# A change to a kernel

A Trainium2 kernel in raw Bass. Each change is traced through the code before it is run; then its result is given, and at the end why.

## The inputs

From the reference program:

~~~python
kernel_name = 'mk_recurrent_d1_jaxref_r4_8e75fa'
~~~

The reference program's inputs, by name, type and shape:

~~~text
L0_attn_x: float32 [8, 1024, 256]
L0_attn_Wq: float32 [256, 256]
L0_attn_Wk: float32 [256, 256]
L0_attn_Wv: float32 [256, 256]
L0_attn_Wo: float32 [256, 256]
L0_attn_rel_emb: float32 [32, 16]
L0_ffn_router_weight: float32 [8, 256]
L0_ffn_gate_up_proj: float32 [8, 512, 256]
L0_ffn_down_proj: float32 [8, 256, 256]
~~~

## The kernel

This version passes the check below. Parts that the changes do not touch are left out, as marked.

~~~python
# ... lines 1 to 5 stand in the diff
BF16 = mybir.dt.bfloat16
I32 = mybir.dt.int32
U32 = mybir.dt.uint32
ALU = mybir.AluOpType
ACT = mybir.ActivationFunctionType
AX = mybir.AxisListType
P = 128
B, S, D = 8, 1024, 256
H, HD = 16, 16
G = 4
NG = H // G
T = S // P
NT = B * T
KD = D // P
E, F = 8, 256
NU = B * NG
EPS = 1e-5
BIG = 1.0e30
LOWEST = -3.0e38
NBUCKET = 32
NREL = 2 * P + P
QCAP = B * S
# ... lines 28 to 33 left out
KROWS = NTERM * HD
MROWS = 3
# ... lines 36 to 42 stand in the diff
            return ctx.enter_context(nc.sbuf_tensor("a_" + name, shape, dt))
        def sem(name):
            return ctx.enter_context(nc.semaphore("a_" + name))
        ps = ctx.enter_context(nc.psum_tensor("a_ps", [P, 8, 512], F32))
        xb = sb("xb", [P, 2, T, D])
# ... lines 48 to 54 stand in the diff
        rev = sb("rev", [P, T, E])
        eoff = sb("eoff", [P, T, E])
# ... lines 57 to 78 left out
        slot = sb("slot", [P, 2, 2 * T], U32)
        dl = sb("dl", [P, 2, T])
# ... lines 81 to 88 left out
        tiles = sb("tiles", [1, E])
# ... lines 90 to 94 left out
        x_loaded = [sem(f"x_loaded{n}") for n in range(2)]
        cst_loaded = sem("cst_loaded")
        dve = sem("dve")
        passed = sem("passed")
# ... lines 99 to 131 left out
        block = ctx.enter_context(nc.Block())
        @block.sync
        def _(sp):
            for dst, name in ((wr, "wr"), (ident, "ident"), (lowerf, "lower"),
                              (rev, "rev"), (eoff, "eoff"), (fone, "fone")):
                sp.dma_start(dst[:], cst[name]).then_inc(cst_loaded, 16)
            sp.dma_start(rel[0:NBUCKET, :], cst["rel"]).then_inc(cst_loaded, 16)
            def load(blk, j):
                sp.dma_start(xb[:, j], x[bass.ds(blk * S, S), :].rearrange("(t p) d -> p t d", p=P)
                             ).then_inc(x_loaded[j], 16)
            def store(blk, j):
                sp.wait_ge(xT_ready, blk * 4 + 4)
                sp.dma_start(xT_dram[bass.ds(blk, 1)].rearrange("o p k s -> (o p) k s"),
                             xT[:, j]).then_inc(xT_stored[j], 16)
                sp.wait_ge(slot_ready, blk + 1)
                sp.dma_start(slots_dram[bass.ds(blk, 1)].rearrange("o p s -> (o p) s"),
                             slot[:, j]).then_inc(slot_stored[j], 16)
                sp.dma_start(dl_dram[bass.ds(blk, 1)].rearrange("o p s -> (o p) s"),
                             dl[:, j]).then_inc(slot_stored[j], 16)
            load(0, 0)
            load(1, 1)
            sp.wait_ge(f_ready, 1)
            sp.dma_start(fvec_dram.rearrange("(h c) r -> h c r", c=2), fsb[:]).then_inc(f_stored, 16)
            sp.wait_ge(zero_ready, 1)
# ... lines 156 to 163 stand in the diff
                             ).then_inc(f_stored, 16)
            sp.wait_ge(f_stored, 16)
            with sp.Fori(0, B // 2 - 1) as i:
# ... lines 167 to 209 left out
        def _(act):
            def root(blk):
                act.wait_ge(var_ready, blk + 1)
                nc.scalar.activation(sd[:], var[:], ACT.Sqrt).then_inc(sd_ready, 1)
            root(0)
            def block_(i, j, last):
                blk = i * 2 + j
                if not isinstance(i, int) or i:
                    act.wait_ge(xT_stored[j], i * 16)
                for c in range(4):
                    act.wait_ge(xnT_psum, blk * 4 + c + 1)
                    nc.scalar.copy(xT[:, j, :, c * 256:(c + 1) * 256],
                                   ps[:, c % 2, :].rearrange("p (k s) -> p k s", k=KD)
                                   ).then_inc(xT_ready, 1)
                    if c == 2 and not last:
                        root(blk + 1)
            pairs(act, block_)
# ... lines 227 to 352 left out
        def _(pe):
# ... lines 354 to 358 left out
            def block_(i, j):
# ... lines 360 to 378 left out
                ins.then_inc(lg_psum, 1)
# ... lines 380 to 392 left out
            M.matmul(ps[:, 3, 0:E], ones[:], acum[:, T, :], start=True, stop=True).then_inc(cnt_psum, 1)
def phase_b(nc, cst, ffn, att, frow_dram, xs, ys, tab):
    U = 4
    with ExitStack() as ctx:
        def sb(name, shape, dt=F32):
            return ctx.enter_context(nc.sbuf_tensor("b_" + name, shape, dt))
        def sem(name):
# ... lines 400 to 406 stand in the diff
        ga = sb("ga", [P, 2, F])
        h = sb("h", [P, 2, F])
        hT = sb("hT", [P, 2, KD, P])
        y = sb("y", [P, 2, D])
        x_loaded = [sem(f"x_loaded{n}") for n in range(U)]
# ... lines 412 to 414 left out
        th_ready = sem("th_ready")
# ... lines 416 to 432 left out
        block = ctx.enter_context(nc.Block())
        @block.sync
        def _(sp):
            def body(i, j):
                t = i * U + j
                if not fixed(t) or t >= U:
                    sp.wait_ge(xT_psum, t - U + 1)
                row = nc.sync.value_load(tab[0:1, 0, bass.ds(t, 1)], min_val=0, max_val=NROW - P)
                sp.dma_start(xt[:, j, :], xs[bass.ds(row, P), :]).then_inc(x_loaded[j], 16)
            skewed = (frow_dram.rearrange("n p r -> n (p r)")[:, P - 1:P - 1 + P * (NREL - 1)]
                      .rearrange("n (p r) -> n p r", p=P))
# ... lines 444 to 457 stand in the diff
        def _(pool):
            def body(i, j):
                t = i * U + j
                pool.wait_ge(y_ready, t + 1)
                pool.dma_start(ys[bass.ds(t * P, P), :], y[:, j % 2, :]).then_inc(y_stored[j % 2], 16)
            loop(pool, body)
            for n in range(2):
                pool.wait_ge(y_stored[n], 16 * (NX // 2))
# ... lines 466 to 472 stand in the diff
                if not fixed(t) or t >= 2:
                    pe.wait_ge(xT_ready, t - 1)
                for k in range(KD):
                    ins = M.transpose(xt_ps[:, j % 2, k * P:(k + 1) * P], xt[:, j, k * P:(k + 1) * P], ident[:])
                ins.then_inc(xT_psum, 1)
            def gate_up(t, j, e):
# ... lines 479 to 481 left out
                for k in range(KD):
                    ins = M.matmul(gu_ps[:, j % 2, :], xT[:, j % 2, k, :],
                                   wgu[:, bass.ds(e, 1), k, :].rearrange("p o n -> p (o n)"),
                                   start=(k == 0), stop=(k == KD - 1))
                ins.then_inc(gu_psum, 1)
            def transpose_h(t, j):
# ... lines 488 to 492 left out
                ins.then_inc(hT_psum, 1)
# ... lines 494 to 504 left out
            def body(i, j):
                t = i * U + j
                if not fixed(t) or t < NX - 1:
                    transpose_x(i, j + 1)
                gate_up(t, j, expert(t))
                if not fixed(t) or t >= 1:
                    transpose_h(t - 1, (j - 1) % U)
                if not fixed(t) or t >= 2:
                    down(t - 2, (j - 2) % U, expert(t - 2))
# ... lines 514 to 526 left out
            def tanh(t, j):
                act.wait_ge(gu_psum, t + 1)
                if not fixed(t) or t >= 2:
                    act.wait_ge(ga_ready, t - 1)
                nc.scalar.activation(th[:, j % 2, :], gu_ps[:, j % 2, 0:F], ACT.Tanh,
                                     scale=0.5).then_inc(th_ready, 1)
# ... lines 533 to 538 left out
            def body(i, j):
                t = i * U + j
                if not fixed(t) or t < NX - 1:
                    copy_x(t + 1, (j + 1) % U)
                tanh(t, j)
                if not fixed(t) or t >= 1:
                    copy_h(t - 1, (j - 1) % U)
# ... lines 546 to 549 left out
        def _(v):
            V = nc.vector
            def swiglu(t, j):
                v.wait_ge(th_ready, t + 1)
                V.scalar_tensor_tensor(out=ga[:, j % 2, :], in0=th[:, j % 2, :], scalar=1.0,
                                       in1=gu_ps[:, j % 2, 0:F], op0=ALU.add, op1=ALU.mult).then_inc(ga_ready, 1)
# ... lines 556 to 558 left out
                V.tensor_tensor(h[:, j % 2, :], gu_ps[:, j % 2, F:2 * F], ga[:, j % 2, :],
                                ALU.mult).then_inc(h_ready, 1)
            def copy_y(i, jj):
# ... lines 562 to 565 left out
                V.tensor_copy(y[:, j % 2, :], y_ps[:, j % 2, 0:D]).then_inc(y_ready, 1)
            def body(i, j):
                t = i * U + j
                swiglu(t, j)
                if not fixed(t) or t >= 2:
                    copy_y(i, j - 2)
# ... lines 572 to 578 stand in the diff
        def sem(name):
            return ctx.enter_context(nc.semaphore("c_" + name))
        ps = ctx.enter_context(nc.psum_tensor("c_ps", [P, 8, 512], F32))
        NS = 3
        st_ps = [ps[:, n, :] for n in range(NS)]
        o_ps = ps[:, 3:5].rearrange("p b n -> p (b n)")
# ... lines 585 to 592 stand in the diff
        kst = sb("kst", [P, NG, G, S], BF16)
        vst = sb("vst", [P, NG, T, G, 2 * HD])
# ... lines 595 to 601 stand in the diff
        mx = sb("mx", [P, G * T])
        mpart = [sb(f"mpart{n}", [G * T, P], BF16) for n in range(3)]
        mr = sb("mr", [G * T, P])
        prob = sb("prob", [P, PS, S])
# ... lines 606 to 611 stand in the diff
        passed = sem("passed")
        x_loaded = sem("x_loaded")
# ... lines 614 to 635 left out
        o_ready = sem("o_ready")
        rs_ready = sem("rs_ready")
# ... lines 638 to 643 stand in the diff
            for qt in range(T):
# ... lines 645 to 676 left out
        PROJ_AT = (19, 29, 44, 50)
# ... lines 678 to 683 stand in the diff
            fixed = isinstance(u, int)
            todo = []
            if not fixed or -1 <= u < NU - 1:
                todo += [*zip(MAX_AT, MAXI), (MT_AT, ("mT",))]
            if not fixed or -2 <= u < NU - 2:
# ... lines 689 to 691 left out
            if fixed and u < 0:
                late = [("ring", it) for _, it in todo if it not in QKT + PROJ]
                early = [("ring", it) for _, it in todo if it in QKT + PROJ]
                split = [("p1", c) for c in range(2)] if u > START else []
# ... lines 696 to 731 left out
        def steps(u):
            r = 0
            for st in plan_of(u):
                if st[0] == "ring":
                    st = (*st, r)
                    r += 1
                yield st
        def later(u, n):
            return not isinstance(u, int) or u >= n
        block = ctx.enter_context(nc.Block())
        @block.sync
        def _(sp):
# ... lines 744 to 748 left out
            def load_stacks(u, j):
                for n, ready in enumerate((p0_ready, p1_ready, p2_ready)):
                    sp.wait_ge(ready, u * 2 + 2)
                    sp.dma_start(part_dram[n], part[n][:]).then_inc(part_stored, 16)
                sp.wait_ge(part_stored, u * 48 + 48)
                half = G * HD * S
                for stack, terms, at in ((qst, QTERM, 0), (kst, KTERM, half)):
                    t = 0
                    while t < NTERM:
# ... lines 758 to 761 left out
                        src = bass.AP(tensor=part_dram.tensor, offset=terms[t] * 2 * half + at,
                                      ap=[[step * 2 * half, n], [G * S, HD], [1, G * S]])
                        sp.dma_start(stack[t * HD:(t + n) * HD, j % NG].rearrange("p h s -> p (h s)"),
                                     src).then_inc(stack_loaded[j % 2], 16)
# ... lines 766 to 771 left out
            def store(u, j, b):
                sp.wait_ge(cn_ready, u + 1)
# ... lines 774 to 779 stand in the diff
                    store(u - 1, (j - 1) % NG, i if j else i - 1)
                if QKT[0] in items:
# ... lines 782 to 792 stand in the diff
        @block.tensor
        def _(pe):
            M = nc.tensor
# ... lines 796 to 812 left out
            def proj(i, j, p, bank):
                if p == 0 and j % NG == 0:
                    pe.wait_ge(x_loaded, (i + j // NG) * 16 + 16)
# ... lines 816 to 858 left out
            def back(u):
# ... lines 860 to 862 left out
                ins.then_inc(o_ready, 1)
            def body(u, i, j):
                for st in steps(u):
# ... lines 866 to 873 left out
                    elif st[0] == "ring":
# ... lines 875 to 881 left out
                        elif it[0] == "mT":
# ... lines 883 to 889 stand in the diff
        @block.vector
        def _(v):
            V = nc.vector
# ... lines 893 to 899 stand in the diff
                out = mp[:].rearrange("p (h q) n -> p h q n", h=G)[:, h0:h0 + per, qt, :]
                if kind == "near":
# ... lines 902 to 904 left out
                    else:
                        v.sem_inc(passed, 1)
                    for h in range(per):
                        ins = V.tensor_tensor_reduce(
                            out=bank[:, h, keys - wn:keys], in0=bank[:, h, keys - wn:keys],
                            in1=biasT[:, (j % NG) * G + h0 + h, 2 * P - wn:2 * P],
                            scale=1.0, scalar=LOWEST, op0=ALU.add, op1=ALU.max,
# ... lines 912 to 914 left out
                ins.then_inc(max_done, 1)
# ... lines 916 to 945 left out
            def body(u, i, j):
                for st in steps(u):
                    if st[0] == "piece" and st[2][2] == 0:
                        add_bias(u, j, st[1], *st[2][:2])
                    elif st[0] == "norm":
                        norm(u - 1, i, j - 1)
                    elif st[0] == "ring" and st[1][0] not in ("proj", "qkT"):
                        it, r = st[1:]
                        v.wait_ge(ring_full, ring_no(u, r) + 1)
                        if it[0] == "mT":
                            mT(u + 1, ring[bank_no(u, r)])
                        else:
                            maxi(u + 1, j + 1, it, ring[bank_no(u, r)])
# ... lines 959 to 961 left out
        def _(act):
            def proj(u, j, p, bank):
# ... lines 964 to 966 left out
                nc.scalar.copy(qkf[:, at, :], src[:, :, 0:w]).then_inc(qkf_ready, 1)
                nc.scalar.copy(vst[:, j % NG, at, :, 0:HD],
                               src[:, :, w:w + G * HD].rearrange("p t (h z) -> p t h z", z=HD)).then_inc(v_ready, 1)
            def qkT(u, c, bank):
# ... lines 971 to 973 left out
                nc.scalar.copy(part[0][:, at], bank).then_inc(p0_ready, 1)
                nc.scalar.copy(rest[:, at], bank).then_inc(flat_ready, 1)
# ... lines 976 to 979 left out
            def piece(u, q, kt, h, c, e):
                if h == 0 and c == 0 and (later(u, 1) or kt >= 2):
# ... lines 982 to 984 left out
                else:
# ... lines 986 to 996 stand in the diff
                        copy_o(u - 1)
                    elif st[0] == "p1":
                        second(u + 2, st[1])
                    elif st[0] == "ring" and st[1][0] in ("proj", "qkT"):
                        it, r = st[1:]
                        act.wait_ge(ring_full, ring_no(u, r) + 1)
                        if it[0] == "proj":
# ... lines 1004 to 1017 stand in the diff
                for c in range(2):
                    at = slice(4 * c, 4 * c + 4)
                    pool.wait_ge(qkf_ready, u * 4 + (2 * c + 2))
                    if later(u, 1) or c:
                        pool.wait_ge(qk_ready, u * 2 + c)
                    nc.gpsimd.tensor_tensor(ra[:], qkf[:, at, :], cos[:, at, :], ALU.mult).then_inc(rope_step, 1)
                    for o in range(2):
                        to, of = slice(o * wh, (o + 1) * wh), slice((1 - o) * wh, (2 - o) * wh)
                        nc.gpsimd.tensor_tensor(halves(rb[:])[:, :, :, to], halves(qkf[:, at, :])[:, :, :, of],
# ... lines 1027 to 1032 stand in the diff
                    nc.gpsimd.tensor_tensor(rest[:, at], rest[:, at], part[0][:, at],
                                            ALU.subtract).then_inc(rest_ready, 1)
                for c in range(2):
                    at = slice(c * 512, (c + 1) * 512)
# ... lines 1037 to 1216 stand in the diff
    xT_dram = nc.dram_tensor("xT", [B, P, KD, S], F32, kind="Internal").ap()
    slots_dram = nc.dram_tensor("slots", [B, P, 2 * T], U32, kind="Internal").ap()
    dl_dram = nc.dram_tensor("logit_diff", [B, P, T], F32, kind="Internal").ap()
# ... lines 1220 to 1225 stand in the diff
        unused = ctx.enter_context(nc.sbuf_tensor("unused", [P, E], F32))
        with ExitStack() as to_c:
            att = ahead(nc, to_c, "att_", {
                "ident": [P, P],
                "wqkv": [P, KD, NG, 3 * G * HD],
                "cos": [P, T, 2 * G * HD],
                "sin": [P, T, 2 * G * HD],
                "bias": [P, 2 * H, 2 * P],
            })
            with ExitStack() as to_b:
# ... lines 1236 to 1243 stand in the diff
    f32 = np.float32
    inv = (f32(1.0) / np.power(f32(10000.0), np.arange(0, HD, 2, dtype=f32) / f32(HD))).astype(f32)
    ang = np.outer(np.arange(S, dtype=f32), inv).astype(f32)
    cos, sin = np.cos(ang), np.sin(ang)
    c16 = np.concatenate([cos, cos], 1)
    s16 = np.concatenate([-sin, sin], 1)
    scale = f32(1.0 / math.sqrt(HD))
# ... lines 1251 to 1307 left out
~~~

## The check

Each version is built for the chip and then run in the instruction-level simulator with its race detector on. The run must end, and the outputs must be finite and agree with the reference within bounds. A version can fail by a data race, a semaphore race, a deadlock, NaN or inf, wrong values, a read of memory that it has not written, or a refusal by the build. The simulator fills memory that was never written with NaN and refuses most reads of bytes that still belong to an earlier tile.

## Change 1, to the kernel above

~~~diff
--- before.py
+++ after.py
@@ -1,5 +1,4 @@
 from contextlib import ExitStack
-from types import SimpleNamespace
 import concourse.bass as bass
 from concourse import mybir
 F32 = mybir.dt.float32
@@ -36,7 +35,7 @@
 def ahead(nc, ctx, prefix, shapes):
     tensors = {name: ctx.enter_context(nc.sbuf_tensor(prefix + name, shape, F32))
                for name, shape in shapes.items()}
-    return SimpleNamespace(loaded=ctx.enter_context(nc.semaphore(prefix + "loaded")), **tensors)
+    return {"loaded": ctx.enter_context(nc.semaphore(prefix + "loaded")), **tensors}
 def phase_a(nc, x, cst, ffn, att, xs, xT_dram, slots_dram, dl_dram, fvec_dram, frow_dram, tab, unused):
     with ExitStack() as ctx:
         def sb(name, shape, dt=F32):
@@ -48,7 +47,7 @@
         xn = sb("xn", [P, 2, T, D])
         xT = sb("xT", [P, 2, KD, S])
         wr = sb("wr", [P, KD, E])
-        ident = att.ident
+        ident = att["ident"]
         lowerf = sb("lowerf", [P, P])
         lower = sb("lower", [P, P], BF16)
         ones = sb("ones", [P, P], BF16)
@@ -156,8 +155,8 @@
             for e in range(E):
                 sp.dma_start(xs[DUMMY + e * P:DUMMY + (e + 1) * P, :], zero[:]).then_inc(dummy_done, 16)
             def for_later(blk):
-                sp.dma_start(ffn.wgu[:, bass.ds(blk, 1)], cst["wgu"][:, bass.ds(blk, 1)]).then_inc(ffn.loaded, 16)
-                sp.dma_start(ffn.wd[:, bass.ds(blk, 1)], cst["wd"][:, bass.ds(blk, 1)]).then_inc(ffn.loaded, 16)
+                sp.dma_start(ffn["wgu"][:, bass.ds(blk, 1)], cst["wgu"][:, bass.ds(blk, 1)]).then_inc(ffn["loaded"], 16)
+                sp.dma_start(ffn["wd"][:, bass.ds(blk, 1)], cst["wd"][:, bass.ds(blk, 1)]).then_inc(ffn["loaded"], 16)
                 share = 2 * H // B
                 sp.dma_start(frow_dram[bass.ds(blk * share, share)],
                              fvec_dram[bass.ds(blk * share, share), :].unsqueeze(1).to_broadcast([share, P, NREL])
@@ -400,7 +399,7 @@
             return ctx.enter_context(nc.semaphore("b_" + name))
         ps = ctx.enter_context(nc.psum_tensor("b_ps", [P, 8, 512], F32))
         xt_ps, gu_ps, ht_ps, y_ps = (ps[:, 2 * n:2 * n + 2] for n in range(4))
-        wgu, wd, ident = ffn.wgu, ffn.wd, att.ident
+        wgu, wd, ident = ffn["wgu"], ffn["wd"], att["ident"]
         xt = sb("xt", [P, U, D])
         xT = sb("xT", [P, 2, KD, P])
         th = sb("th", [P, 2, F])
@@ -444,14 +443,14 @@
             assert NX // U - 2 == 2 * H
             for j in range(U):
                 body(0, j)
-            for dst, name in ((att.wqkv, "wqkv"), (att.cos, "cos"), (att.sin, "sin")):
-                sp.dma_start(dst[:], cst[name]).then_inc(att.loaded, 16)
+            for dst, name in ((att["wqkv"], "wqkv"), (att["cos"], "cos"), (att["sin"], "sin")):
+                sp.dma_start(dst[:], cst[name]).then_inc(att["loaded"], 16)
             with sp.Fori(1, NX // U - 1) as i:
                 for j in range(U):
                     body(i, j)
-                sp.dma_start(att.bias[:, bass.ds(i - 1, 1), :].rearrange("p o r -> p (o r)"),
+                sp.dma_start(att["bias"][:, bass.ds(i - 1, 1), :].rearrange("p o r -> p (o r)"),
                              skewed[bass.ds(i - 1, 1), :, 0:2 * P].rearrange("o p r -> (o p) r")
-                             ).then_inc(att.loaded, 16)
+                             ).then_inc(att["loaded"], 16)
             for j in range(U):
                 body(NX // U - 1, j)
         @block.gpsimd
@@ -466,7 +465,7 @@
         @block.tensor
         def _(pe):
             M = nc.tensor
-            pe.wait_ge(ffn.loaded, 16 * 2 * E)
+            pe.wait_ge(ffn["loaded"], 16 * 2 * E)
             def transpose_x(i, jj):
                 t, j = i * U + jj, jj % U
                 pe.wait_ge(x_loaded[j], (i + jj // U) * 16 + 16)
@@ -572,7 +571,7 @@
             loop(v, body)
             copy_y(NX // U, -2)
             copy_y(NX // U, -1)
-def phase_c(nc, att, xT_dram, part_dram, ctx_dram):
+def phase_c(nc, att, xT_dram, part_dram, ctx_dram, slots_dram, dl_dram, unused, ys, gate_dram):
     with ExitStack() as ctx:
         def sb(name, shape, dt=F32):
             return ctx.enter_context(nc.sbuf_tensor("c_" + name, shape, dt))
@@ -585,8 +584,8 @@
         NR = 3
         ring = [ps[:, 5 + n, :] for n in range(NR)]
         PS = 2 * G
-        ident, wqkv, cos, sin = att.ident, att.wqkv, att.cos, att.sin
-        tables = att.bias[:].rearrange("p (h c) r -> p h c r", c=2)
+        ident, wqkv, cos, sin = att["ident"], att["wqkv"], att["cos"], att["sin"]
+        tables = att["bias"][:].rearrange("p (h c) r -> p h c r", c=2)
         bias, biasT = tables[:, :, 0], tables[:, :, 1]
         xT = sb("xT", [P, KD, S])
         qst = sb("qst", [P, NG, G, S], BF16)
@@ -595,7 +594,7 @@
         qkf = sb("qkf", [P, T, 2 * G * HD])
         ra = sb("ra", [P, T // 2, 2 * G * HD])
         rb = sb("rb", [P, T // 2, 2 * G * HD])
-        qk = sb("qk", [P, T, 2 * G * HD])
+        qk = qkf
         part = [sb(f"part{n}", [P, S], BF16) for n in range(3)]
         rest = sb("rest", [P, S])
         mp = sb("mp", [P, G * T, 3])
@@ -606,6 +605,20 @@
         oT = sb("oT", [P, S])
         rs = sb("rs", [P, T * G])
         cn = sb("cn", [P, 2, T, G * HD])
+        TU = NT // NU
+        slot = sb("slot", [P, B, 2 * T], U32)
+        yf = sb("yf", [P, B, 2 * T])
+        yg = sb("yg", [P, B, 2 * T])
+        dl = sb("dl", [P, B, T])
+        ex = sb("ex", [P, B, T])
+        w1 = sb("w1", [P, B, T])
+        w2 = sb("w2", [P, B, T])
+        yrow = sb("yrow", [P, NU, 2, TU])
+        yw = sb("yw", [P, NU, 2, TU])
+        row_now = sb("row_now", [P, 2, TU], U32)
+        w_now = sb("w_now", [P, 2, TU])
+        y = sb("y", [P, 2, TU, D])
+        z = sb("z", [P, TU, D])
         kones = sem("kones")
         vones = sem("vones")
         mp_set = sem("mp_set")
@@ -638,6 +651,17 @@
         cn_ready = sem("cn_ready")
         cn_stored = [sem(f"cn_stored{n}") for n in range(2)]
         NW = 3 + 2 * H
+        tab_loaded = sem("tab_loaded")
+        w_step = sem("w_step")
+        y_step = sem("y_step")
+        yrow_ready = sem("yrow_ready")
+        now_ready = sem("now_ready")
+        y_loaded = sem("y_loaded")
+        z_step = sem("z_step")
+        z_ready = sem("z_ready")
+        th_ready = sem("th_ready")
+        g_ready = sem("g_ready")
+        g_stored = sem("g_stored")
         NSTACK = 6
         def max_items():
             out = []
@@ -678,6 +702,7 @@
         MT_AT = 55
         P1_AT = 18
         END_AT = (2, 5, 6)
+        GATE_AT = 50
         START = -3
         assert len(MAX_AT) == NMAX
         def plan(u):
@@ -774,6 +799,8 @@
                 sp.dma_start(ctx_dram[bass.ds(b * S, S), j * G * HD:(j + 1) * G * HD]
                              .rearrange("(t p) d -> p t d", p=P), cn[:, j % 2]).then_inc(cn_stored[j % 2], 16)
             load_x(0)
+            sp.dma_start(slot[:], slots_dram.rearrange("b p s -> p b s")).then_inc(tab_loaded, 16)
+            sp.dma_start(dl[:], dl_dram.rearrange("b p s -> p b s")).then_inc(tab_loaded, 16)
             def body(u, i, j):
                 items = ring_of(u)
                 if later(u, 1):
@@ -782,11 +809,18 @@
                     if later(u, -1):
                         sp.wait_ge(stack_loaded[(j + 1) % 2], (i * 2 + (j + 1) // 2 + 1) * 16 * NSTACK)
                     load_stacks(u + 2, (j + 2) % NG)
+                if later(u, 0):
+                    store_gate(u)
                 if MAXI[0] in items:
                     load_m(u + 1, (j + 1) % NG)
                 if j == 0 and not (isinstance(i, int) and i == B - 1):
                     load_x(i + 1)
+            def store_gate(u):
+                sp.wait_ge(g_ready, u + 1)
+                sp.dma_start(gate_dram[bass.ds(u * TU * P, TU * P), :].rearrange("(t p) d -> p t d", p=P),
+                             z[:]).then_inc(g_stored, 16)
             run(sp, body)
+            sp.wait_ge(g_stored, 16 * NU)
             store(NU - 1, NG - 1, B - 1)
             for n in range(2):
                 sp.wait_ge(cn_stored[n], 16 * (NU // 2))
@@ -883,7 +917,7 @@
                             mT(u + 1, bank)
                         else:
                             maxi(u + 1, i, j + 1, it, bank)
-            pe.wait_ge(att.loaded, 16 * NW)
+            pe.wait_ge(att["loaded"], 16 * NW)
             run(pe, body)
             pv(NU - 1, NG - 1, *PV[-1])
             back(NU - 1)
@@ -893,7 +927,32 @@
             V.memset(mp[:], LOWEST).then_inc(mp_set, 1)
             v.wait_ge(mp_set, 1)
             V.memset(kst[KROWS:KROWS + MROWS].rearrange("p a h s -> p (a h s)"), 1.0).then_inc(kones, 1)
-            v.wait_ge(att.loaded, 16 * NW)
+            v.wait_ge(tab_loaded, 32)
+            V.tensor_copy(yf[:], slot[:]).then_inc(y_step, 1)
+            v.wait_ge(y_step, 1)
+            for e in range(1, E):
+                V.tensor_scalar(yg[:], slot[:], float(e * QCAP), None, ALU.is_ge).then_inc(y_step, 1)
+                v.wait_ge(y_step, 2 * e)
+                V.scalar_tensor_tensor(out=yf[:], in0=yg[:], scalar=unused[:, e - 1:e], in1=yf[:],
+                                       op0=ALU.mult, op1=ALU.subtract, reverse1=True).then_inc(y_step, 1)
+                v.wait_ge(y_step, 2 * e + 1)
+            for c in range(2):
+                V.tensor_copy(yrow[:, :, c, :].rearrange("p (b j) t -> p b j t", b=B),
+                              yf[:, :, c * T:(c + 1) * T].rearrange("p b (j t) -> p b j t", t=TU)
+                              ).then_inc(yrow_ready, 1)
+            v.wait_ge(w_step, 1)
+            V.tensor_scalar(w2[:], ex[:], 1.0, None, ALU.add).then_inc(w_step, 1)
+            v.wait_ge(w_step, 2)
+            V.reciprocal(w2[:], w2[:]).then_inc(w_step, 1)
+            v.wait_ge(w_step, 3)
+            V.tensor_scalar(w1[:], w2[:], 0.5, None, ALU.mult).then_inc(w_step, 1)
+            v.wait_ge(w_step, 4)
+            V.tensor_tensor(w2[:], w1[:], ex[:], ALU.mult).then_inc(w_step, 1)
+            v.wait_ge(w_step, 5)
+            for c, w in enumerate((w1, w2)):
+                V.tensor_copy(yw[:, :, c, :].rearrange("p (b j) t -> p b j t", b=B),
+                              w[:].rearrange("p b (j t) -> p b j t", t=TU)).then_inc(yrow_ready, 1)
+            v.wait_ge(att["loaded"], 16 * NW)
             def maxi(u, j, it, bank):
                 kind, qt, h0, per, k0, keys = it
                 bank = bank[:, 0:per * keys].rearrange("p (h k) -> p h k", h=per)
@@ -986,11 +1045,16 @@
                     act.wait_ge(st_full, u * NP + q + 1)
                 nc.scalar.activation(prob[:, (kt * G + h) % PS, c:e], st_ps[q % NS][:, 0:e - c],
                                      ACT.Exp).then_inc(exped, 1)
+            def tanh(u):
+                act.wait_ge(z_ready, u + 1)
+                nc.scalar.activation(y[:, 0], z[:], ACT.Tanh, scale=0.5).then_inc(th_ready, 1)
             def copy_o(u):
                 act.wait_ge(pv_done, u * NPV + NPV)
                 nc.scalar.copy(oT[:], o_ps).then_inc(oT_ready, 1)
             def body(u, i, j):
-                for st in steps(u):
+                for n, st in enumerate(steps(u)):
+                    if n == GATE_AT and later(u, 0):
+                        tanh(u)
                     if st[0] == "piece":
                         piece(u, st[1], *st[2])
                     elif st[0] == "last":
@@ -1004,14 +1068,16 @@
                             proj(u + 3, j + 3, it[1], ring[bank_no(u, r)])
                         else:
                             qkT(u + 2, it[1], ring[bank_no(u, r)])
+            act.wait_ge(tab_loaded, 32)
+            nc.scalar.activation(ex[:], dl[:], ACT.Exp).then_inc(w_step, 1)
             run(act, body)
             copy_o(NU - 1)
         @block.gpsimd
         def _(pool):
             nc.gpsimd.memset(vst[:, :, :, :, HD + 1:2 * HD], 0.0).then_inc(vones, 1)
             nc.gpsimd.memset(vst[:, :, :, :, HD:HD + 1], 1.0).then_inc(vones, 1)
-            pool.wait_ge(att.loaded, 16 * NW)
-            def unit(u):
+            pool.wait_ge(att["loaded"], 16 * NW)
+            def rope(u):
                 wh = G * HD // 2
                 def halves(a):
                     return a.rearrange("p t (a z) -> p t a z", a=2)
@@ -1027,6 +1093,7 @@
                                                 halves(sin[:, at, :])[:, :, :, to], ALU.mult).then_inc(rope_step, 1)
                     pool.wait_ge(rope_step, u * 6 + (3 * c + 3))
                     nc.gpsimd.tensor_tensor(qk[:, at, :], ra[:], rb[:], ALU.add).then_inc(qk_ready, 1)
+            def split(u):
                 for c in range(2):
                     at = slice(c * 512, (c + 1) * 512)
                     pool.wait_ge(flat_ready, u * 2 + (c + 1))
@@ -1037,180 +1104,166 @@
                     pool.wait_ge(p1_ready, u * 2 + (c + 1))
                     nc.gpsimd.tensor_tensor(part[2][:, at], rest[:, at], part[1][:, at],
                                             ALU.subtract).then_inc(p2_ready, 1)
-            unit(0)
-            with pool.Fori(1, NU) as u:
-                unit(u)
-def phase_d(nc, x, cst, ctx_dram, ys, slots_dram, dl_dram, unused, out):
+            def gather(u):
+                if later(u, 1):
+                    pool.wait_ge(g_ready, u)
+                nc.gpsimd.tensor_copy(row_now[:], yrow[:, bass.ds(u, 1)].rearrange("p o c t -> p (o c) t")
+                                      ).then_inc(now_ready, 1)
+                nc.gpsimd.tensor_copy(w_now[:], yw[:, bass.ds(u, 1)].rearrange("p o c t -> p (o c) t")
+                                      ).then_inc(now_ready, 1)
+                pool.wait_ge(now_ready, u * 2 + 2)
+                pool.sem_inc(passed, 1)
+                for c in range(2):
+                    for t in range(TU):
+                        nc.gpsimd.indirect_dma_start(
+                            y[:, c, t, :], None, ys[:, :],
+                            bass.IndirectOffsetOnAxis(ap=row_now[:, c, t:t + 1], axis=0)
+                        ).then_inc(y_loaded, 16)
+            def gate(u, half):
+                if half == 0:
+                    pool.wait_ge(y_loaded, u * (16 * 2 * TU) + 16 * 2 * TU)
+                    nc.gpsimd.tensor_tensor(y[:].rearrange("p c t d -> p (c t) d"), y[:].rearrange("p c t d -> p (c t) d"),
+                                            w_now[:].rearrange("p c t -> p (c t)").unsqueeze(2)
+                                            .to_broadcast([P, 2 * TU, D]), ALU.mult).then_inc(z_step, 1)
+                    pool.wait_ge(z_step, u * 2 + 1)
+                    if later(u, 1):
+                        pool.wait_ge(g_stored, u * 16)
+                    nc.gpsimd.tensor_tensor(z[:], y[:, 0], y[:, 1], ALU.add).then_inc(z_ready, 1)
+                else:
+                    pool.wait_ge(th_ready, u + 1)
+                    nc.gpsimd.tensor_tensor(y[:, 1], y[:, 0], z[:], ALU.mult).then_inc(z_step, 1)
+                    pool.wait_ge(z_step, u * 2 + 2)
+                    nc.gpsimd.tensor_tensor(z[:], z[:], y[:, 1], ALU.add).then_inc(g_ready, 1)
+            def body(u):
+                gather(u)
+                if not (isinstance(u, int) and u + 2 >= NU):
+                    split(u + 2)
+                gate(u, 0)
+                gate(u, 1)
+                if not (isinstance(u, int) and u + 3 >= NU):
+                    rope(u + 3)
+            rope(0)
+            for u in range(2):
+                split(u)
+                rope(u + 1)
+            pool.wait_ge(yrow_ready, 4)
+            body(0)
+            with pool.Fori(1, NU - 3) as u:
+                body(u)
+            for u in range(NU - 3, NU):
+                body(u)
+def phase_d(nc, x, cst, ident, ctx_dram, gate_dram, out):
     with ExitStack() as ctx:
         def sb(name, shape, dt=F32):
             return ctx.enter_context(nc.sbuf_tensor("d_" + name, shape, dt))
         def sem(name):
             return ctx.enter_context(nc.semaphore("d_" + name))
-        ps = ctx.enter_context(nc.psum_tensor("d_ps", [P, 8, 512], F32))
-        ident = sb("ident", [P, P])
+        ps = ctx.enter_context(nc.psum_tensor("d_ps", [P, 4, 512], F32))
         wo = sb("wo", [P, KD, D])
-        slot = sb("slot", [P, B, 2 * T], U32)
-        yf = sb("yf", [P, B, 2 * T])
-        yg = sb("yg", [P, B, 2 * T])
-        yi = sb("yi", [P, B, 2 * T], U32)
-        dl = sb("dl", [P, B, T])
-        ex = sb("ex", [P, B, T])
-        den = sb("den", [P, B, T])
-        w1 = sb("w1", [P, B, T])
-        w2 = sb("w2", [P, B, T])
         cx = sb("cx", [P, 2, T, D])
         xr = sb("xr", [P, 2, T, D])
-        y1 = sb("y1", [P, 2, T, D])
-        y2 = sb("y2", [P, 2, T, D])
+        g2 = sb("g2", [P, 2, T, D])
         cT = sb("cT", [P, 2, D])
-        fa = sb("fa", [P, 2, D])
-        fb = sb("fb", [P, 2, D])
-        th = sb("th", [P, 2, D])
-        fc = sb("fc", [P, 2, D])
         fd = sb("fd", [P, 2, D])
         ob = sb("ob", [P, 2, T, D])
         cst_loaded = sem("cst_loaded")
-        w_ready = sem("w_ready")
-        w_step = sem("w_step")
-        y_step = sem("y_step")
-        yi_ready = sem("yi_ready")
         c_loaded = [sem(f"c_loaded{n}") for n in range(2)]
-        x_loaded = [sem(f"x_loaded{n}") for n in range(2)]
-        y_loaded = [sem(f"y_loaded{n}") for n in range(2)]
         cT_psum = sem("cT_psum")
         cT_ready = sem("cT_ready")
         s_psum = sem("s_psum")
-        fa_ready = sem("fa_ready")
-        fb_ready = sem("fb_ready")
-        th_ready = sem("th_ready")
-        fc_ready = sem("fc_ready")
         fd_ready = sem("fd_ready")
         o_ready = sem("o_ready")
         o_stored = [sem(f"o_stored{n}") for n in range(2)]
         block = ctx.enter_context(nc.Block())
-        def old(b, n):
-            return not isinstance(b, int) or b >= n
+        def later(i, n):
+            return not isinstance(i, int) or i >= n
+        def tiles(eng, body):
+            for j in range(2):
+                for t in range(T):
+                    body(0, j, t)
+            with eng.Fori(1, B // 2 - 1) as i:
+                for j in range(2):
+                    for t in range(T):
+                        body(i, j, t)
+            for j in range(2):
+                for t in range(T):
+                    body(B // 2 - 1, j, t)
         @block.sync
         def _(sp):
-            sp.dma_start(ident[:], cst["ident"]).then_inc(cst_loaded, 16)
             sp.dma_start(wo[:], cst["wo"]).then_inc(cst_loaded, 16)
-            sp.dma_start(slot[:], slots_dram.rearrange("b p s -> p b s")).then_inc(cst_loaded, 16)
-            sp.dma_start(dl[:], dl_dram.rearrange("b p s -> p b s")).then_inc(cst_loaded, 16)
-            for b in range(B):
-                j = b % 2
-                if b >= 2:
-                    sp.wait_ge(cT_psum, (b - 1) * T)
-                    sp.wait_ge(o_ready, (b - 1) * T)
-                rows = slice(b * S, (b + 1) * S)
-                sp.dma_start(cx[:, j], ctx_dram[rows, :].rearrange("(t p) d -> p t d", p=P)).then_inc(c_loaded[j], 16)
-                sp.dma_start(xr[:, j], x[rows, :].rearrange("(t p) d -> p t d", p=P)).then_inc(x_loaded[j], 16)
-                if b >= 1:
-                    sp.wait_ge(o_ready, b * T)
-                    sp.dma_start(out[(b - 1) * S:b * S, :].rearrange("(t p) d -> p t d", p=P),
-                                 ob[:, 1 - j]).then_inc(o_stored[1 - j], 16)
-            sp.wait_ge(o_ready, B * T)
-            sp.dma_start(out[(B - 1) * S:B * S, :].rearrange("(t p) d -> p t d", p=P),
-                         ob[:, (B - 1) % 2]).then_inc(o_stored[(B - 1) % 2], 16)
-            for n in range(2):
-                sp.wait_ge(o_stored[n], 16 * (B // 2))
-        @block.gpsimd
-        def _(pool):
-            pool.wait_ge(yi_ready, 1)
-            for b in range(B):
-                if b >= 2:
-                    pool.wait_ge(fb_ready, (b - 1) * T)
-                for t in range(T):
-                    for c, y in ((0, y1), (1, y2)):
-                        nc.gpsimd.indirect_dma_start(
-                            y[:, b % 2, t, :], None, ys[:, :],
-                            bass.IndirectOffsetOnAxis(ap=yi[:, b, c * T + t:c * T + t + 1], axis=0)
-                        ).then_inc(y_loaded[b % 2], 16)
+            def load(b, j):
+                rows = bass.ds(b * S, S)
+                for dst, src in ((cx, ctx_dram), (g2, gate_dram), (xr, x)):
+                    sp.dma_start(dst[:, j], src[rows, :].rearrange("(t p) d -> p t d", p=P)).then_inc(c_loaded[j], 16)
+            def store(b, j):
+                sp.wait_ge(o_ready, b * T + T)
+                sp.dma_start(out[bass.ds(b * S, S), :].rearrange("(t p) d -> p t d", p=P),
+                             ob[:, j]).then_inc(o_stored[j], 16)
+            load(0, 0)
+            load(1, 1)
+            with sp.Fori(0, B // 2 - 1) as i:
+                for j in range(2):
+                    store(i * 2 + j, j)
+                    load(i * 2 + j + 2, j)
+            for j in range(2):
+                store(B - 2 + j, j)
+            for j in range(2):
+                sp.wait_ge(o_stored[j], 16 * (B // 2))
         @block.tensor
         def _(pe):
             M = nc.tensor
-            pe.wait_ge(cst_loaded, 64)
-            def tile(i, b, t):
-                pass
-            for b in range(B):
-                pe.wait_ge(c_loaded[b % 2], 16 * (b // 2 + 1))
-                for t in range(T):
-                    i = b * T + t
-                    if i >= 2:
-                        pe.wait_ge(cT_ready, i - 1)
-                    for k in range(KD):
-                        ins = M.transpose(ps[:, i % 2, k * P:(k + 1) * P], cx[:, b % 2, t, k * P:(k + 1) * P], ident[:])
-                    ins.then_inc(cT_psum, 1)
-                    pe.wait_ge(cT_ready, i + 1)
-                    if i >= 2:
-                        pe.wait_ge(fd_ready, i - 1)
-                    for k in range(KD):
-                        ins = M.matmul(ps[:, 2 + i % 2, 0:D], cT[:, i % 2, k * P:(k + 1) * P], wo[:, k, :],
-                                       start=(k == 0), stop=(k == KD - 1))
-                    ins.then_inc(s_psum, 1)
+            pe.wait_ge(cst_loaded, 16)
+            def transpose(i, j, t):
+                n = (i * 2 + j) * T + t
+                if t == 0:
+                    pe.wait_ge(c_loaded[j % 2], i * 48 + (48 if j < 2 else 96))
+                if later(i, 1) or j or t >= 2:
+                    pe.wait_ge(cT_ready, n - 1)
+                for k in range(KD):
+                    ins = M.transpose(ps[:, t % 2, k * P:(k + 1) * P], cx[:, j % 2, t, k * P:(k + 1) * P], ident[:])
+                ins.then_inc(cT_psum, 1)
+            def project(i, j, t):
+                n = (i * 2 + j) * T + t
+                pe.wait_ge(cT_ready, n + 1)
+                if later(i, 1) or j or t >= 2:
+                    pe.wait_ge(fd_ready, n - 1)
+                for k in range(KD):
+                    ins = M.matmul(ps[:, 2 + t % 2, 0:D], cT[:, t % 2, k * P:(k + 1) * P], wo[:, k, :],
+                                   start=(k == 0), stop=(k == KD - 1))
+                ins.then_inc(s_psum, 1)
+            def body(i, j, t):
+                if not (isinstance(i, int) and i == B // 2 - 1 and j == 1 and t == T - 1):
+                    transpose(i, *((j, t + 1) if t < T - 1 else (j + 1, 0)))
+                project(i, j, t)
+            transpose(0, 0, 0)
+            tiles(pe, body)
         @block.scalar
         def _(act):
-            act.wait_ge(cst_loaded, 64)
-            nc.scalar.activation(ex[:], dl[:], ACT.Exp).then_inc(w_step, 1)
-            for i in range(NT):
-                act.wait_ge(cT_psum, i + 1)
-                if i >= 2:
-                    act.wait_ge(s_psum, i - 1)
-                nc.scalar.copy(cT[:, i % 2, :], ps[:, i % 2, 0:D]).then_inc(cT_ready, 1)
-                act.wait_ge(fb_ready, i + 1)
-                if i >= 2:
-                    act.wait_ge(fc_ready, i - 1)
-                nc.scalar.activation(th[:, i % 2, :], fb[:, i % 2, :], ACT.Tanh, scale=0.5).then_inc(th_ready, 1)
+            def body(i, j, t):
+                n = (i * 2 + j) * T + t
+                act.wait_ge(cT_psum, n + 1)
+                if later(i, 1) or j or t >= 2:
+                    act.wait_ge(s_psum, n - 1)
+                nc.scalar.copy(cT[:, t % 2, :], ps[:, t % 2, 0:D]).then_inc(cT_ready, 1)
+            tiles(act, body)
         @block.vector
         def _(v):
             V = nc.vector
-            v.wait_ge(cst_loaded, 64)
-            V.tensor_copy(yf[:], slot[:]).then_inc(y_step, 1)
-            v.wait_ge(y_step, 1)
-            for e in range(1, E):
-                V.tensor_scalar(yg[:], slot[:], float(e * QCAP), None, ALU.is_ge).then_inc(y_step, 1)
-                v.wait_ge(y_step, 2 * e)
-                V.scalar_tensor_tensor(out=yf[:], in0=yg[:], scalar=unused[:, e - 1:e], in1=yf[:],
-                                       op0=ALU.mult, op1=ALU.subtract, reverse1=True).then_inc(y_step, 1)
-                v.wait_ge(y_step, 2 * e + 1)
-            V.tensor_copy(yi[:], yf[:]).then_inc(yi_ready, 1)
-            v.wait_ge(w_step, 1)
-            V.tensor_scalar(den[:], ex[:], 1.0, None, ALU.add).then_inc(w_step, 1)
-            v.wait_ge(w_step, 2)
-            V.reciprocal(den[:], den[:]).then_inc(w_step, 1)
-            v.wait_ge(w_step, 3)
-            V.tensor_scalar(w1[:], den[:], 0.5, None, ALU.mult).then_inc(w_step, 1)
-            v.wait_ge(w_step, 4)
-            V.tensor_tensor(w2[:], w1[:], ex[:], ALU.mult).then_inc(w_step, 1)
-            v.wait_ge(w_step, 5)
-            def mix(i):
-                b, t = i // T, i % T
+            def body(i, j, t):
+                n = (i * 2 + j) * T + t
                 if t == 0:
-                    v.wait_ge(y_loaded[b % 2], 32 * T * (b // 2 + 1))
-                    v.wait_ge(x_loaded[b % 2], 16 * (b // 2 + 1))
-                V.tensor_scalar(fa[:, i % 2, :], y1[:, b % 2, t, :], w1[:, b, t:t + 1], None,
-                                ALU.mult).then_inc(fa_ready, 1)
-                v.wait_ge(fa_ready, i + 1)
-                V.scalar_tensor_tensor(out=fb[:, i % 2, :], in0=y2[:, b % 2, t, :], scalar=w2[:, b, t:t + 1],
-                                       in1=fa[:, i % 2, :], op0=ALU.mult, op1=ALU.add).then_inc(fb_ready, 1)
-            def gate(i):
-                b, t = i // T, i % T
-                v.wait_ge(th_ready, i + 1)
-                V.scalar_tensor_tensor(out=fc[:, i % 2, :], in0=th[:, i % 2, :], scalar=1.0,
-                                       in1=fb[:, i % 2, :], op0=ALU.add, op1=ALU.mult).then_inc(fc_ready, 1)
-                v.wait_ge(fc_ready, i + 1)
-                v.wait_ge(s_psum, i + 1)
-                V.tensor_tensor(fd[:, i % 2, :], ps[:, 2 + i % 2, 0:D], fc[:, i % 2, :],
+                    v.wait_ge(c_loaded[j], i * 48 + 48)
+                v.wait_ge(s_psum, n + 1)
+                if later(i, 1) or j or t >= 2:
+                    v.wait_ge(o_ready, n - 1)
+                V.tensor_tensor(fd[:, t % 2, :], ps[:, 2 + t % 2, 0:D], g2[:, j, t, :],
                                 ALU.mult).then_inc(fd_ready, 1)
-                v.wait_ge(fd_ready, i + 1)
-                if t == 0 and b >= 2:
-                    v.wait_ge(o_stored[b % 2], 16 * (b // 2))
-                V.scalar_tensor_tensor(out=ob[:, b % 2, t, :], in0=fd[:, i % 2, :], scalar=0.5,
-                                       in1=xr[:, b % 2, t, :], op0=ALU.mult, op1=ALU.add).then_inc(o_ready, 1)
-            for i in range(NT + 1):
-                if i < NT:
-                    mix(i)
-                if i:
-                    gate(i - 1)
+                v.wait_ge(fd_ready, n + 1)
+                if t == 0 and later(i, 1):
+                    v.wait_ge(o_stored[j], i * 16)
+                V.scalar_tensor_tensor(out=ob[:, j, t, :], in0=fd[:, t % 2, :], scalar=0.5,
+                                       in1=xr[:, j, t, :], op0=ALU.mult, op1=ALU.add).then_inc(o_ready, 1)
+            tiles(v, body)
 def build(nc, x, cst, out):
     xs = nc.dram_tensor("queue_x", [NROW, D], F32, kind="Internal").ap()
     ys = nc.dram_tensor("tiles_y", [NX * P, D], F32, kind="Internal").ap()
@@ -1220,6 +1273,7 @@
     fvec_dram = nc.dram_tensor("bias_by_distance", [2 * H, NREL], F32, kind="Internal").ap()
     frow_dram = nc.dram_tensor("bias_rows", [2 * H, P, NREL], F32, kind="Internal").ap()
     part_dram = nc.dram_tensor("parts", [3, P, S], BF16, kind="Internal").ap()
+    gate_dram = nc.dram_tensor("gate", [B * S, D], F32, kind="Internal").ap()
     ctx_dram = nc.dram_tensor("context", [B * S, D], F32, kind="Internal").ap()
     with ExitStack() as ctx:
         tab = ctx.enter_context(nc.sbuf_tensor("tile_table", [1, 2, NX], I32))
@@ -1236,8 +1290,8 @@
                 ffn = ahead(nc, to_b, "ffn_", {"wgu": [P, E, KD, 2 * F], "wd": [P, E, KD, D]})
                 phase_a(nc, x, cst, ffn, att, xs, xT_dram, slots_dram, dl_dram, fvec_dram, frow_dram, tab, unused)
                 phase_b(nc, cst, ffn, att, frow_dram, xs, ys, tab)
-            phase_c(nc, att, xT_dram, part_dram, ctx_dram)
-        phase_d(nc, x, cst, ctx_dram, ys, slots_dram, dl_dram, unused, out)
+            phase_c(nc, att, xT_dram, part_dram, ctx_dram, slots_dram, dl_dram, unused, ys, gate_dram)
+            phase_d(nc, x, cst, att["ident"], ctx_dram, gate_dram, out)
 def shape_constants():
     import math
     import numpy as np
~~~

### Trace

1. Hunks in order.
- `ahead` returns a dict; `att.x` and `ffn.x` become subscripts in phases A, B and C.
- Phase C: `qk = qkf`; 13 new SBUF tensors and 11 new semaphores; `GATE_AT = 50`.
- SP: loads `slot` and `dl`, adds `store_gate`.
- DVE: row and weight prologue. ACT: `ex` prologue and `tanh(u)` at step 50.
- Pool: `unit` split into `rope` and `split`, plus `gather` and `gate`.
- Phase D: gather, weights and gate removed; `g2` read from `gate_dram`; `Fori` loops; `ident` taken from `att`; call placed inside `to_c`.

2. Dict. Keys are the shape names plus "loaded". Every printed use is converted, and `ident`, `wgu`, `wd`, `wqkv`, `cos`, `sin`, `bias` are keys. Closed.

3. Space in phase C, bytes per partition.
- Outer: `tab` 2*136*4 = 1088 (NX = 136 from `NX // U - 2 == 2 * H`), `unused` 32.
- `att`: 512+6144+4096+4096+32768 = 47616.
- Existing C: xT 8192, qst 32768, kst 32768, vst 16384, qkf 4096, ra 2048, rb 2048, part 6144, rest 4096, mp 384, mx 128, mpart 768, mr 512, prob 32768, oT 4096, rs 128, cn 4096 = 151424.
- New, TU = 64/32 = 2: slot, yf, yg 1536; dl, ex, w1, w2 1024; yrow, yw 1024; row_now, w_now 32; y 4096; z 2048 = 9760.
- Total 209920. The Trainium skill's SBUF page gives about 208 KiB usable, so about 2,900 remain. A 32-byte rounding of the small tensors adds only tens of bytes. Phase D adds about 71680 to `att`. It fits.

4. Does `qk = qkf` lose data inside rope? `ra` and `rb` read `qkf[:, at]`, then `pool.wait_ge(rope_step, u * 6 + (3 * c + 3))` precedes the write of `qk[:, at]`. For u=0, c=0 that is 3, and all three products are done. Half c=1 uses other tiles. Closed by that wait.

5. Can ACT's `copy(qkf[:, at, :], ...)` for unit u+3 overwrite `qk` of u+2 before the PE transposes it? ACT's lines in `proj` are partly left out, but `act.wait_ge(ring_full, ring_no(u, r) + 1)` is printed. In stage u the PE works on qkT(u+2) and proj(u+3). `second(u + 2)` at `P1_AT = 18` consumes what the qkT copies feed, so the qkT items lie before position 18, and the first projection is at 19. The tensor-engine page says matmuls complete in program order, so the projection's `ring_full` follows the transposes' reads. In the negative stages the QKT list appears to enter `todo` ahead of PROJ; the lines that place it are left out. Nothing printed contradicts the order.

6. Pool order. Before: rope(0), split(0), rope(1), split(1), and so on. After: rope(0), split(0), rope(1), split(1), rope(2), then body(0) has split(2) and rope(3). A middle trip, body(10), has split(12) and rope(13). The Fori ends at u=28 with split(30) and rope(31); body(29) does split(31); 30 and 31 only gate. The sequence is unchanged and complete, so the counts in `rope_step`, `qk_ready` and `p2_ready` agree.

7. DVE prologue. `slot` is waited for with `tab_loaded` 32, both DMAs in full. `y_step` runs 1, then 2e and 2e+1, ending at 15, all waited. `w_step`: ACT makes 1 and DVE waits for it before 2 to 5, so the values are ordered. w1 = 0.5/(1+ex), w2 = w1*ex, the old formula. `yrow_ready` reaches 4, and the Pool waits for 4. `slots_dram`, `dl_dram` and `unused` come from phase A; the waits that end their stores are left out.

8. Index map. Unit u = b*NG+j covers tiles 2j and 2j+1 of block b. `yrow[:, u, c, t]` = yf[b, c*T+2j+t]. The gate rows start at u*256 = b*1024+j*256. Unit 5: b=1, j=1, rows 1280 to 1535. Correct. The fp32 to uint32 copy is in SBUF on Pool, and rows below 17408 are exact in fp32.

9. Gather reuse. `pool.wait_ge(g_ready, u)` precedes unit u, so the last read of `y` and `z` by unit u-1 is done; its DMAs that read `row_now` were awaited by `y_loaded`, 64 per unit (64 at u=0, 2048 at u=31), always the full count. `now_ready` u*2+2 precedes the DMAs, as the GPSIMD page requires for cross-core reads. `passed` gains an increment by Pool; no printed wait uses it.

10. Gate. The multiply increments `z_step` to 2u+1, waited for. Before `z` is rewritten, `g_stored` u*16 has the earlier store complete. `z_ready` u+1 frees `y[:, 0]` for ACT's tanh. `th_ready` u+1 precedes `y[:, 1] = y0*z`; `z_step` 2u+2 precedes `z = z + y1`. SP stores after `g_ready` u+1. The result z*(1+tanh(z/2)) matches the old `fc`. Closed on every pair.

11. Does ACT's `tanh(u)` close a cycle? It waits for gate(u,0), behind split(u+2), which needs ACT's qkT copies and `second`, at or before plan position 18 of stage u. `tanh` stands at step 50 counting inserted items. The full plan is left out; 18 positions plus the inserted ring and end items before them should stay under 50. Late stages have fewer ring items, but 48 causal pieces (4 heads, 12 chunks) plus other steps exceed 50. Gate(u,1) needs only that tanh, and rope(u+3) is needed only in stage u+1. No cycle shows.

12. SP order in body(u): `store(u-1)`, `load_stacks(u+2)`, `store_gate(u)`, `load_m(u+1)`. `store_gate(u)` waits for tanh(u), which needs only split(u+2), not `load_m(u+1)`. gate(u,0) needs `store_gate(u-1)`, which is issued in the preceding body. At the end `g_stored` 512 is met after 32 stores, then `store(NU-1)`. Closed.

13. Phase D. `c_loaded[j]` rises 48 per block. PE waits i*48+48, or i*48+96 for the next pair's first tile, which loads into j%2 = 0. The reload follows `o_ready` b*T+T, after all readers of cx, g2 and xr. n=0 and n=1 skip the reuse waits; n=2 waits for `cT_ready` 1 and `fd_ready` 1; the last n=63 issues no further transpose. Transposes use banks 0 and 1, projections 2 and 3. `fd` reuse waits for `o_ready` n-1, and `ob` waits for `o_stored[j]` i*16. The transpose at j=1, t=7 needs load(2i+2), issued after block 2i, already finishing without it. No cycle.

14. Weighing. No certain fault appears. The riskiest access is the ACT write into the aliased `qkf`, closed by the projection's `ring_full` wait behind in-order PE transposes. What remains is the unseen plan, namely step 50 against `P1_AT`, and about 3 KiB of free SBUF. The forecast is a pass.

Verdict before the run: it passes the check (chance of passing: 76 in 100).

### Result

The version passed the check.

## Why change 1 passed

A near version deadlocked:

~~~text
DeadlockException: Deadlock detected!
simulate(): machine quiescent with 62 timeline(s) still parked — deadlock:
  core 0 I-10756: parked on SemWait { wait: SyncWait { sync_type: semaphore, id: 190, ant_name: Some("c_z_ready"), wait_mode: sem_ge_imm, wait_value: Some(1), wait_reg: None }, receive_overhead_ns: 8 }
  core 0 I-12888: parked on SemWait { wait: SyncWait { sync_type: semaphore, id: 156, ant_name: Some("c_qkf_ready"), wait_mode: sem_ge_imm, wait_value: Some(14), wait_reg: None }, receive_overhead_ns: 8 }
[cut]
~~~

From that version to this one (the hunks that bear on the fault; 11 others are left out):

~~~diff
--- before.py
+++ after.py
@@ -704,5 +703,5 @@
         P1_AT = 18
         END_AT = (2, 5, 6)
-        GATE_AT = 40
+        GATE_AT = 50
         START = -3
         assert len(MAX_AT) == NMAX
@@ -1078,6 +1077,6 @@
             nc.gpsimd.memset(vst[:, :, :, :, HD + 1:2 * HD], 0.0).then_inc(vones, 1)
             nc.gpsimd.memset(vst[:, :, :, :, HD:HD + 1], 1.0).then_inc(vones, 1)
-            pool.wait_ge(att.loaded, 16 * NW)
-            def unit(u):
+            pool.wait_ge(att["loaded"], 16 * NW)
+            def rope(u):
                 wh = G * HD // 2
                 def halves(a):
@@ -1095,4 +1094,5 @@
                     pool.wait_ge(rope_step, u * 6 + (3 * c + 3))
                     nc.gpsimd.tensor_tensor(qk[:, at, :], ra[:], rb[:], ALU.add).then_inc(qk_ready, 1)
+            def split(u):
                 for c in range(2):
                     at = slice(c * 512, (c + 1) * 512)
@@ -1135,21 +1135,22 @@
                     pool.wait_ge(z_step, u * 2 + 2)
                     nc.gpsimd.tensor_tensor(z[:], z[:], y[:, 1], ALU.add).then_inc(g_ready, 1)
-            AHEAD = 3
-            for u in range(AHEAD):
-                unit(u)
-            pool.wait_ge(yrow_ready, 4)
-            gather(0)
-            unit(AHEAD)
-            gate(0, 0)
-            gate(0, 1)
-            with pool.Fori(1, NU - AHEAD) as u:
+            def body(u):
                 gather(u)
-                unit(u + AHEAD)
+                if not (isinstance(u, int) and u + 2 >= NU):
+                    split(u + 2)
                 gate(u, 0)
                 gate(u, 1)
-            for u in range(NU - AHEAD, NU):
-                gather(u)
-                gate(u, 0)
-                gate(u, 1)
+                if not (isinstance(u, int) and u + 3 >= NU):
+                    rope(u + 3)
+            rope(0)
+            for u in range(2):
+                split(u)
+                rope(u + 1)
+            pool.wait_ge(yrow_ready, 4)
+            body(0)
+            with pool.Fori(1, NU - 3) as u:
+                body(u)
+            for u in range(NU - 3, NU):
+                body(u)
 def phase_d(nc, x, cst, ident, ctx_dram, gate_dram, out):
     with ExitStack() as ctx:
~~~

The easiest thing to break was the order on the Pool queue between rope, split and gate, against ACT's `tanh(u)`.

In the near version each trip called the whole `unit(u + AHEAD)` before `gate(u, 0)`. For u=0 that is `unit(3)`, whose first wait is `qkf_ready` at 3*4+2 = 14. The message shows exactly that wait parked, likely Pool's, next to `c_z_ready` at 1, which is `tanh(0)` on ACT. ACT makes both `qkf_ready` increments needed beyond 12 in `proj` for unit 3 during stage 0, and it stopped at `GATE_AT = 40` before either. `z_ready` comes only from `gate(0, 0)`, queued behind `unit(3)`. The cycle closes.

Now the body runs `split(u + 2)`, then both gate halves, then `rope(u + 3)`. `split(2)` needs `qkT(u + 2)` copies and `second(u + 2)`, which ACT does in stage 0, with `P1_AT = 18`; Pool's wait for the projections of unit 3 no longer stands before the gate.

Raising `GATE_AT` to 50 alone (not run) would not suffice by the code: `split(3)` needs `flat_ready` 7, from stage 1, after `tanh(0)`. The deciding rule, in-order engine queues with blocking waits, follows from the code and the message.

On a chip. No chip run of this version is shown, and a pass in the simulator leaves that open.

The trace in hindsight. The forecast was right. Step 11 decided it: `tanh(u)` needs `gate(u,0)`, which in its trip stands behind `gather(u)` and `split(u+2)` but not `rope(u+3)`, and `rope(u+3)` is needed only in stage u+1. Step 6 supplied the new Pool order. Step 9 says too much of `z`: SP's store of unit u-1 reads it after `g_ready`, and only the `g_stored` wait of step 10 covers that read. 

The 209920-byte sum recounts, leaving about 2,900 of about 212,800, and the run settles that it fits. Steps 5 and 11 rested on the left-out plan: where the qkT items fall, and whether step 50 comes after `second`. The run shows no deadlock there and no race in the `qkf` alias in the simulator.

To carry over. When work is added to an in-order queue whose result another engine awaits mid-stage, check that every wait queued ahead of it that depends on that engine, directly or through others, is met by steps which that engine performs before its own wait. Splitting a helper so that only its already-fed half stands in front can remove the cycle.
